# A change to a kernel

A Trainium2 kernel in Tile for eight cores. Each change is traced through the code before it is run; then its result is given, and at the end why.

## The inputs

From the reference program:

~~~python
kernel_name = 'mk_early_fusion_d1_tok_img1024_r4_6d58b0'
~~~

The reference program's inputs, by name, type and shape, before any split over the cores:

~~~text
x: bfloat16 [64, 3, 96, 96]
txt: bfloat16 [64, 32, 256]
L0_tok_W: bfloat16 [256, 768]
L0_tok_b: bfloat16 [256]
L0_tok_cls_token: bfloat16 [1, 1, 256]
L0_tok_pos_embedding: bfloat16 [1, 37, 256]
L0_attn_Wqkv: bfloat16 [256, 768]
L0_attn_bqkv: bfloat16 [768]
L0_attn_Wout: bfloat16 [256, 256]
L0_attn_bout: bfloat16 [256]
L0_ffn_wg: bfloat16 [256, 8]
L0_ffn_w1: bfloat16 [8, 256, 1024]
L0_ffn_b1: bfloat16 [8, 1024]
L0_ffn_w2: bfloat16 [8, 1024, 256]
L0_ffn_b2: bfloat16 [8, 256]
~~~

## The kernel

This version passes the check below. Parts that the changes do not touch are left out, as marked.

~~~python
import concourse.bass as bass
import concourse.tile as tile
from concourse import mybir
from concourse.libnrt import TRN2_NUM_CORES_PER_NODE, PhysicalAddress, get_dma_mask_from_physical, logical_to_physical_core_id
from concourse.masks import make_identity
from concourse.kernels.custom_comms.mesh import tile_mesh_allgather_device
F32 = mybir.dt.float32
BF = mybir.dt.bfloat16
U32 = mybir.dt.uint32
ALU = mybir.AluOpType
ACTF = mybir.ActivationFunctionType
AX = mybir.AxisListType
NT = 552
NTP = 640
E = 8
C = 192
CA = 128
CB = C - CA
CAP = 1104.0
GROUPS = [list(range(8))]
NP = [128, 128, 108, 108, 80]
def local_to_global():
    t = [[b * 69 + 37 + n for b in range(4 * i, 4 * i + 4) for n in range(32)] for i in range(2)]
    t += [[b * 69 + 1 + n for b in bs for n in range(36)] for bs in ((0, 1, 2), (3, 4, 5), (6, 7))]
    t[4] += [b * 69 for b in range(8)]
    return t
def input_shard_spec():
    s = (("core_a", "core_b", "hbm"), None, None)
    return {"x": s + (None,), "txt": s}
def kernel(tc, ins, outs):
    nc = tc.nc
    out = outs[0]
    x, txt = ins["x"], ins["txt"]
    pid = nc.vector.partition_id()
    nc.scalar.preload_act_table_set("natural_log_exp_and_others")
    with tc.sbuf_pool(name="const", bufs=1) as cp, tc.sbuf_pool(name="sb", bufs=1) as sb, \
            tc.tile_pool(name="dr", bufs=1, space=bass.MemoryType.DRAM) as dr, \
            tc.sbuf_pool(name="pP", bufs=2) as pPool:
        ea_cm = tc.sbuf_pool(name="ea", bufs=1)
        ea = ea_cm.__enter__()
        ET = mybir.EngineType
        ms = tc.manual_schedule(engines={ET.PE, ET.Activation, ET.DVE, ET.Pool})
        ms.__enter__()
        xs = [ea.tile([96, 768], BF, name=f"xs{c}") for c in range(3)]
        for c, eng in enumerate((nc.sync, nc.scalar, nc.sync)):
            eng.dma_start(out=xs[c][:], in_=x[:, c].rearrange("b (r s) w -> b r (s w)", s=8))
        Wn = ea.tile([128, 2, 768], BF, name="Wn")
        for c, eng in enumerate((nc.scalar, nc.sync)):
            eng.dma_start(out=Wn[:, c], in_=ins["L0_tok_W"][c * 128:c * 128 + 128, :])
        V = ea.tile([39, 256], BF, name="V")
        nc.scalar.dma_start(out=V[0:37], in_=ins["L0_tok_pos_embedding"][0])
        T = ea.tile([128, 2, 256], BF, name="T")
        nc.sync.dma_start(out=T[:], in_=txt.rearrange("(t b) n d -> (b n) t d", t=2))
        nc.scalar.dma_start(out=V[37:38], in_=ins["L0_tok_cls_token"][0])
        nc.sync.dma_start(out=V[38:39], in_=ins["L0_tok_b"].rearrange("(o d) -> o d", o=1))
        Wqkv = ea.tile([128, 2, 768], BF, name="Wqkv")
        nc.sync.dma_start(out=Wqkv[:], in_=ins["L0_attn_Wqkv"].rearrange("(c p) e -> p c e", p=128))
        bqkv = ins["L0_attn_bqkv"].rearrange("(o d) -> o d", o=1)
        bkv = ea.tile([1, 512], BF, name="bkv")
        nc.sync.dma_start(out=bkv[:], in_=bqkv[:, 256:768])
        Vb = ea.tile([33, 256], BF, name="Vb")
        nc.sync.dma_start(out=Vb[32:33], in_=bqkv[:, 0:256])
        nc.sync.dma_start(out=Vb[0:32], in_=ins["L0_ffn_b1"].rearrange("e (j d) -> (e j) d", j=4))
        boutB = ea.tile([128, 256], BF, name="boutB")
        nc.sync.dma_start(out=boutB[:], in_=ins["L0_attn_bout"][:].partition_broadcast(128))
        Wout = ea.tile([128, 2, 256], BF, name="Wout")
        nc.sync.dma_start(out=Wout[:], in_=ins["L0_attn_Wout"].rearrange("(c p) e -> p c e", p=128))
        wg = sb.tile([128, 2, 8], BF, name="wg")
        nc.sync.dma_start(out=wg[:], in_=ins["L0_ffn_wg"].rearrange("(c p) e -> p c e", p=128))
        b2 = sb.tile([8, 256], BF, name="b2")
        nc.sync.dma_start(out=b2[:], in_=ins["L0_ffn_b2"][:, :])
        w1 = [sb.tile([128, 2, 1024], BF, name=f"w1_{e}") for e in range(E)]
        w2 = [sb.tile([128, 8, 256], BF, name=f"w2_{e}") for e in range(E)]
        for e in range(E):
            nc.sync.dma_start(out=w1[e][:], in_=ins["L0_ffn_w1"][e].rearrange("(c p) h -> p c h", p=128))
            nc.sync.dma_start(out=w2[e][:], in_=ins["L0_ffn_w2"][e].rearrange("(c p) d -> p c d", p=128))
        gp = nc.gpsimd
        def iota(ap, pattern, base, mult=0):
            gp.iota(ap, pattern=pattern, base=base, channel_multiplier=mult, allow_small_or_imprecise_dtypes=True)
        ones = cp.tile([128, 512], BF, name="ones")
        nc.vector.memset(ones[:], 1.0)
        S = ea.tile([39, 3, 128], BF, name="S")
        nc.vector.memset(S[:], 0.0)
        eps = cp.tile([128, 1], F32, name="eps")
        nc.vector.memset(eps[:], 1e-5)
        avgf = cp.tile([128, 128], F32, name="avgf")
        nc.vector.memset(avgf[:], 1.0 / 256)
        onesf = cp.tile([1, 128], F32, name="onesf")
        nc.vector.memset(onesf[:], 1.0)
        ident = cp.tile([128, 128], BF, name="ident")
        make_identity(nc, ident[:])
        origc = cp.tile([128, 5], F32, name="origc")
        pv = cp.tile([128, 4], F32, name="pv")
        iota(pv[:, 0:1], [[0, 1]], 0, 1)
        gp.tensor_scalar(out=pv[:, 1:2], in0=pv[:, 0:1], scalar1=36.0, scalar2=33.0, op0=ALU.is_ge, op1=ALU.mult)
        gp.tensor_scalar(out=pv[:, 2:3], in0=pv[:, 0:1], scalar1=72.0, scalar2=None, op0=ALU.is_ge)
        gp.tensor_scalar(out=pv[:, 3:4], in0=pv[:, 0:1], scalar1=69.0, scalar2=-4968.0 - 415.0, op0=ALU.mult, op1=ALU.add)
        for t in range(2):
# ... lines 99 to 102 left out
        gp.tensor_tensor(out=pv[:, 3:4], in0=pv[:, 3:4], in1=pv[:, 2:3], op=ALU.mult)
        gp.tensor_scalar(out=pv[:, 2:3], in0=pv[:, 2:3], scalar1=33.0, scalar2=None, op0=ALU.mult)
        gp.tensor_tensor(out=pv[:, 3:4], in0=pv[:, 3:4], in1=pv[:, 1:2], op=ALU.add)
        gp.tensor_tensor(out=pv[:, 1:2], in0=pv[:, 1:2], in1=pv[:, 2:3], op=ALU.add)
# ... lines 107 to 109 left out
        iota69 = cp.tile([128, 8], F32, name="iota69")
        iota(iota69[:], [[69, 8]], 0)
        def pick(ap, pattern, base):
            gp.affine_select(out=ap, in_=ap, pattern=pattern, compare_op=ALU.not_equal, fill=1.0, base=base,
                             channel_multiplier=1)
# ... lines 115 to 120 left out
        identf = cp.tile([128, 128], F32, name="identf")
        gp.tensor_copy(out=identf[:], in_=ident[:])
        sel = cp.tile([128, 5, 8], F32, name="sel")
        sel2 = cp.tile([128, 5, 8], F32, name="sel2")
        def image_select():
            nc.vector.tensor_tensor(out=sel[:], in0=origc[:].unsqueeze(2).to_broadcast([128, 5, 8]),
                                    in1=iota69[:].unsqueeze(1).to_broadcast([128, 5, 8]), op=ALU.subtract)
            nc.vector.tensor_scalar(out=sel2[:], in0=sel[:], scalar1=69.0, scalar2=None, op0=ALU.is_lt)
            nc.vector.scalar_tensor_tensor(out=sel[:], in0=sel[:], scalar=0.0, in1=sel2[:], op0=ALU.is_ge, op1=ALU.mult)
        iotaN = ea.tile([128, NTP], F32, name="iotaN")
        origr = ea.tile([128, 5, 128], F32, name="origr")
        Perm = cp.tile([128, 5, NTP], BF, name="Perm")
        L = cp.tile([128, 5, NTP], BF, name="L")
        U = cp.tile([128, 128], BF, name="U")
        iotaC = cp.tile([128, C], BF, name="iotaC")
        iota8 = cp.tile([128, 8], F32, name="iota8")
        iotap = cp.tile([128, 2], F32, name="iotap")
        rmask = cp.tile([128, 8, 8], F32, name="rmask")
        def build_perm(i):
            gp.tensor_scalar(out=Perm[:, i], in0=iotaN[:], scalar1=origc[:, i:i + 1], scalar2=None, op0=ALU.is_equal)
        def routing_consts():
            gp.affine_select(out=U[:], in_=ones[:, 0:128], pattern=[[1, 128]], compare_op=ALU.is_gt, fill=0.0,
                             base=0, channel_multiplier=-1)
            iota(iotaC[:], [[1, C]], 0)
            iota(iota8[:], [[1, 8]], 0)
            for p0, p1, col, base in ((0, 128, 0, 0), (0, 64, 1, CA), (64, 128, 1, CA)):
                iota(iotap[p0:p1, col:col + 1], [[0, 1]], base, 1)
            gp.memset(rmask[:], 1.0)
            gp.affine_select(out=rmask[:], in_=rmask[:], pattern=[[1, 8], [-1, 8]], compare_op=ALU.is_gt,
                             fill=0.0, base=0, channel_multiplier=0)
        def build_L():
            gp.memset(origr[:], 2000.0)
            iota(origr[:, 0:2, :].rearrange("p t (b n) -> p (t b) n", b=4), [[69, 8], [1, 32]], 37)
            for j, nb in enumerate((3, 3, 2)):
                iota(origr[:, 2 + j, 0:36 * nb].rearrange("p (b n) -> p b n", b=nb), [[69, nb], [1, 36]], 1 + 207 * j)
            iota(origr[:, 4, 72:80], [[69, 8]], 0)
            for i in range(5):
                gp.tensor_scalar(out=L[:, i], in0=origr[:].rearrange("p j q -> p (j q)"), scalar1=origc[:, i:i + 1],
                                 scalar2=None, op0=ALU.is_gt)
        xq = ea.tile([96, 3, 6, 8, 16], BF, name="xq")
        xT = ea.tile([128, 3, 2, 288], BF, name="xT")
        Wt = ea.tile([128, 6, 256], BF, name="Wt")
        VT = sb.tile([128, 2, 33], F32, name="VT")
        wgf = sb.tile([128, 2, 8], F32, name="wgf")
        xnT = ea.tile([128, 2, NTP], BF, name="xnT")
        hres = ea.tile([128, 5, 256], F32, name="hres")
        kvw = ea.tile([128, 5, 256], BF, name="kvw")
        kn = sb.tile([128, 5], F32, name="kn")
        selrk = sb.tile([128, 5, 8], BF, name="selrk")
        qb = ea.tile([128, 2, NTP], BF, name="qb")
        sqq = ea.tile([128, 2, NTP], BF, name="sqq")
        qk = ea.tile([128, 2, NTP], BF, name="qk")
        nc.vector.memset(qk[:, :, 256:NTP], 0.0)
        h2 = ea.tile([128, 5, 256], F32, name="h2")
        h2b = sb.tile([128, 5, 256], BF, name="h2b")
        h2T = ea.tile([128, 5, 2, 128], F32, name="h2T")
        tm = sb.tile([128, 5, 256], BF, name="tm")
        wk_cm = tc.sbuf_pool(name="wk", bufs=5)
        wk = wk_cm.__enter__()
        def rsqrt(out_, in_, bias=None):
            nc.scalar.activation(out=out_, in_=in_, func=ACTF.Ln, **({} if bias is None else {"bias": bias}))
            nc.scalar.activation(out=out_, in_=out_, func=ACTF.Exp, scale=-0.5)
        with tc.psum_pool(name="ps", bufs=8) as pp:
            def ps(shape, dt, nm):
                return pp.tile(shape, dt, name=nm, tag="ps")
            def warm(k):
                w = ps([128, 512], F32, "warm")
                for _ in range(k):
                    nc.tensor.matmul(w[:], lhsT=ones[:, 0:128], rhs=ones[:], start=True, stop=True)
            def x_transpose(c, eng):
                xps = ps([128, 6, 96], BF, "xps")
                for w in range(6):
                    nc.tensor.transpose(xps[:, w, :], xq[:, c, w].rearrange("r s q -> r (s q)"), ident[0:96, 0:96])
                eng(out=xT[:, c].rearrange("p s (r w) -> p s r w", w=6), in_=xps[:].rearrange("p w (r s) -> p s r w", s=2))
            def w_transpose(c, h, eng):
                wps = ps([128, 3, 128], BF, "wps")
                for q in range(3):
                    nc.tensor.transpose(wps[:, q, :], Wn[:, c, (3 * h + q) * 128:(3 * h + q) * 128 + 128], ident[:])
                eng(out=Wt[:, 3 * h:3 * h + 3, c * 128:c * 128 + 128], in_=wps[:])
            hsrc = {0: T[:, 0, :], 1: T[:, 1, :]}
            st, mv, xn, kvp, qps = {}, {}, {}, {}, {}
            rsd = sb.tile([128, 5], F32, name="rsd")
            def patches(j):
                n = (108, 108, 72)[j]
                hps = ps([128, 256], F32, "hps")
                nc.tensor.matmul(hps[:], lhsT=S[:, j, :], rhs=V[:], start=True, stop=False, skip_group_check=True)
                for q in range(6):
                    nc.tensor.matmul(hps[0:n], lhsT=xT[:, q // 2, q % 2, 108 * j:108 * j + n], rhs=Wt[:, q, :],
                                     start=False, stop=(q == 5), skip_group_check=True)
                hsrc[2 + j] = hps[:]
            def ln_stats(i):
                st = wk.tile([128, 6], F32, name="st")
                nc.vector.bn_stats(out=st[:], in_=hsrc[i])
                mv[i] = wk.tile([128, 2], F32, name="mv")
                nc.vector.bn_aggr(out=mv[i][:], in_=st[:])
            def ln_rs(i):
                rsqrt(rsd[:, i:i + 1], mv[i][:, 1:2], eps[:])
            def ln_xn(i):
                xn[i] = wk.tile([128, 256], BF, name="xn")
                nc.vector.tensor_scalar(out=xn[i][:], in0=hsrc[i], scalar1=mv[i][:, 0:1], scalar2=rsd[:, i:i + 1],
                                        op0=ALU.subtract, op1=ALU.mult)
            def ln_transpose(i, eng):
                tps = ps([128, 2, 128], BF, "tps")
                for c in range(2):
                    nc.tensor.transpose(tps[:, c, :], xn[i][:, c * 128:c * 128 + 128], ident[:])
                eng(out=xnT[:, :, i * 128:i * 128 + 128], in_=tps[:])
            def residual(i):
                nc.vector.tensor_tensor(out=hres[:, i], in0=hsrc[i], in1=boutB[:], op=ALU.add)
            def kv_pe(i):
                kvp[i] = ps([128, 512], F32, "kvp")
                nc.tensor.matmul(kvp[i][:], lhsT=ones[0:1, 0:128], rhs=bkv[:], start=True, stop=False)
                for c in range(2):
                    nc.tensor.matmul(kvp[i][:], lhsT=xnT[:, c, i * 128:i * 128 + 128], rhs=Wqkv[:, c, 256:768],
                                     start=False, stop=(c == 1))
            def kv_post(i):
                ks = wk.tile([128, 256], BF, name="ks")
                nc.scalar.copy(out=ks[:], in_=kvp[i][:, 0:256])
                junk = wk.tile([128, 256], BF, name="junk")
                nc.scalar.activation(out=junk[:], in_=kvp[i][:, 0:256], func=ACTF.Square, accum_out=kn[:, i:i + 1])
                nc.vector.tensor_tensor(out=kvw[:, i], in0=ks[:], in1=kvp[i][:, 256:512], op=ALU.mult)
            def rk(i0, i1):
                rsqrt(kn[:, i0:i1], kn[:, i0:i1])
                nc.vector.tensor_tensor(out=selrk[:, i0:i1], in0=sel[:, i0:i1],
                                        in1=kn[:, i0:i1].unsqueeze(2).to_broadcast([128, i1 - i0, 8]), op=ALU.mult)
            def q_pe(t0, t1):
                for m in range(2):
                    qps[m] = ps([128, t1 - t0], F32, "qps")
                    for c in range(2):
                        nc.tensor.matmul(qps[m][:], lhsT=Wqkv[:, c, m * 128:m * 128 + 128], rhs=xnT[:, c, t0:t1],
                                         start=(c == 0), stop=(c == 1))
            def q_post(t0, t1):
                for m in range(2):
                    nc.vector.tensor_scalar(out=qb[:, m, t0:t1], in0=qps[m][:], scalar1=VT[:, m, 32:33], scalar2=None, op0=ALU.add)
                    nc.scalar.activation(out=sqq[:, m, t0:t1], in_=qps[m][:], func=ACTF.Square, bias=VT[:, m, 32:33])
# ... lines 255 to 320 left out
            for c in range(2):
                for i in range(5):
                    nc.tensor.matmul(kvT[:, c, :], lhsT=kvw[0:NP[i], i, c * 128:c * 128 + 128], rhs=selrk[0:NP[i], i],
                                     start=(i == 0 and c == 0), stop=(i == 4), skip_group_check=True)
            kvs = sb.tile([128, 2, 8], BF, name="kvs")
            vcopy(out=kvs[:], in_=kvT[:])
            qnp = ps([128, 5], F32, "qnp")
            for i in range(5):
                for c in range(2):
                    nc.tensor.matmul(qnp[:, i:i + 1], lhsT=sqq[:, c, i * 128:i * 128 + 128], rhs=ones[:, 0:1],
                                     start=(i == 0 and c == 0), stop=(c == 1), skip_group_check=True)
            rq = sb.tile([128, 5], F32, name="rq")
            rsqrt(rq[:], qnp[:])
            def times_kv(c, t0, b0, nb, n):
                f = lambda a: a[:, c, t0:t0 + nb * n].rearrange("p (b n) -> p b n", b=nb)
                nc.vector.tensor_tensor(out=f(qk), in0=f(qb), in1=kvs[:, c, b0:b0 + nb].unsqueeze(2).to_broadcast([128, nb, n]), op=ALU.mult)
# ... lines 337 to 340 left out
            wgr = sb.tile([128, 2, 8], F32, name="wgr")
            nc.scalar.copy(out=wgr[:], in_=wg[:])
            for c in range(2):
                nc.tensor.matmul(gps[:], lhsT=avgf[:], rhs=wgr[:, c], start=(c == 0), stop=(c == 1))
            ops_ = {}
            for i in range(5):
                ops_[i] = ps([128, 256], F32, "ops_")
                for c in range(2):
                    nc.tensor.matmul(ops_[i][:], lhsT=qk[:, c, i * 128:i * 128 + 128], rhs=Wout[:, c, :], start=(c == 0), stop=(c == 1))
            for i in range(5):
                nc.vector.scalar_tensor_tensor(out=h2[:, i], in0=ops_[i][:], scalar=rq[:, i:i + 1], in1=hres[:, i], op0=ALU.mult, op1=ALU.add)
                hps = ps([128, 2, 128], F32, "h2ps")
                for c in range(2):
                    nc.tensor.transpose(hps[:, c, :], h2[:, i, c * 128:c * 128 + 128], identf[:])
                nc.scalar.copy(out=h2T[:, i], in_=hps[:])
            for i in range(5):
                nc.scalar.copy(out=h2b[:, i], in_=h2[:, i])
            nc.vector.tensor_tensor(out=wgf[:], in0=wgr[:], in1=gps[:].unsqueeze(1).to_broadcast([128, 2, 8]), op=ALU.subtract)
            lps = ps([128, 5, 8], F32, "lps")
            for i in range(5):
                for c in range(2):
                    nc.tensor.matmul(lps[:, i, :], lhsT=h2T[:, i, c], rhs=wgf[:, c], start=(c == 0), stop=(c == 1))
            mv2 = sb.tile([128, 5, 2], F32, name="mv2")
            rs2 = sb.tile([128, 5], F32, name="rs2")
            for i in range(5):
                st2 = wk.tile([128, 6], F32, name="st")
# ... lines 367 to 369 left out
            nm = sb.tile([128, 5], F32, name="nm")
# ... lines 371 to 376 left out
            lg = sb.tile([128, 5, 8], F32, name="lg")
            vcopy(out=lg[:], in_=lps[:])
        wk_cm.__exit__(None, None, None)
        ea_cm.__exit__(None, None, None)
        with tc.psum_pool(name="ps2", bufs=1) as pp, tc.psum_pool(name="ps3", bufs=2) as pq, \
                tc.sbuf_pool(name="ff", bufs=2) as ff, tc.sbuf_pool(name="hP", bufs=4) as hP, \
                tc.sbuf_pool(name="tP", bufs=6) as tP, \
                tc.sbuf_pool(name="fin", bufs=1) as fin:
            def misc(shape):
                return pp.tile(shape, F32, name="misc", tag="misc")
            acc = pp.tile([128, 6, 256], F32, name="acc")
            l2g = local_to_global()
            for j in range(5):
                hit = [i for i in range(5) if any(t // 128 == j for t in l2g[i])]
                for n, i in enumerate(hit):
                    nc.tensor.matmul(acc[:, j, :], lhsT=Perm[0:NP[i], i, j * 128:j * 128 + 128], rhs=h2b[0:NP[i], i],
                                     start=(n == 0 and j % 2 == 0), stop=False, skip_group_check=True)
            mx = sb.tile([128, 5, 8], F32, name="mx")
            ix = sb.tile([128, 5, 8], U32, name="ix")
# ... lines 396 to 399 left out
            M = sb.tile([128, 5, 2, 8], BF, name="M")
            nc.vector.tensor_tensor(out=M[:], in0=iota8[:].unsqueeze(1).unsqueeze(1).to_broadcast([128, 5, 2, 8]),
                                    in1=ix[:, :, 0:2].unsqueeze(3).to_broadcast([128, 5, 2, 8]), op=ALU.is_equal)
            Ms = sb.tile([128, 5, 8], BF, name="Ms")
            nc.vector.tensor_tensor(out=Ms[:], in0=M[:, :, 0], in1=M[:, :, 1], op=ALU.add)
            rps = misc([128, 5, 8])
            for i in range(5):
                nc.tensor.matmul(rps[:, i, :], lhsT=U[:], rhs=Ms[:, i], start=(i == 0), stop=(i == 0), skip_group_check=True)
            for i in range(4):
                for j in range(i + 1, 5):
                    nc.tensor.matmul(rps[:, j, :], lhsT=ones[0:NP[i], 0:128], rhs=Ms[0:NP[i], i], start=False, stop=(i == j - 1), skip_group_check=True)
            big = sb.tile([128, 5, 8], F32, name="big")
            nc.vector.tensor_scalar(out=big[:], in0=Ms[:], scalar1=-1000.0, scalar2=1000.0, op0=ALU.mult, op1=ALU.add)
            sp = sb.tile([128, 5, 8], F32, name="sp")
            nc.vector.tensor_tensor(out=sp[:], in0=rps[:], in1=big[:], op=ALU.add)
            Mf = M[:].rearrange("p i k e -> p i (k e)")
            cps = pp.tile([1, 16], F32, name="yps", tag="yps")
            for i in range(5):
                nc.tensor.matmul(cps[:], lhsT=ones[0:NP[i], 0:1], rhs=Mf[0:NP[i], i], start=(i == 0), stop=(i == 4))
            def build_P(e):
                P = pPool.tile([128, 5, C], BF, name="P")
                for i in range(5):
                    nc.vector.tensor_scalar(out=P[:, i, :], in0=iotaC[:], scalar1=sp[:, i, e:e + 1], scalar2=None, op0=ALU.is_equal)
                return P
            Pe = {0: build_P(0)}
            every = sb.tile([1, 8, 16], F32, name="every")
            mine = sb.tile([1, 16], F32, name="mine")
            nc.vector.tensor_copy(out=mine[:], in_=cps[:])
            cnt = sb.tile([1, 9], F32, name="cnt")
            cnti = sb.tile([1, 9], mybir.dt.int32, name="cnti")
            def count():
                nc.vector.tensor_tensor(out=cnt[:, 0:8], in0=mine[:, 0:8], in1=mine[:, 8:16], op=ALU.add)
                nc.vector.tensor_reduce(out=cnt[:, 8:9], in_=cnt[:, 0:8], axis=AX.X, op=ALU.max)
                nc.vector.tensor_copy(out=cnti[:], in_=cnt[:])
            dl = sb.tile([128, 5, 8], F32, name="dl")
            nc.vector.tensor_tensor(out=dl[:], in0=mx[:], in1=mx[:, :, 0:1].to_broadcast([128, 5, 8]), op=ALU.subtract)
            nc.vector.tensor_tensor(out=dl[:], in0=dl[:], in1=rs2[:].unsqueeze(2).to_broadcast([128, 5, 8]), op=ALU.mult)
            ex = sb.tile([128, 5, 8], F32, name="ex")
            nc.scalar.activation(out=ex[:], in_=dl[:], func=ACTF.Exp)
            first_gelu = sb.tile([1, 1], F32, name="first_gelu")
            nc.scalar.activation(out=first_gelu[:], in_=ex[0:1, 0, 0:1], func=ACTF.Gelu)
            xg, hTs, yA, yC, PA, PC = {}, {}, {}, {}, {}, {}
            def mm(*a, **k):
                return lambda: nc.tensor.matmul(*a, **k)
            def gather(e):
                xps = pp.tile([128, 2, C], F32, name="xps")
                xg[e] = ff.tile([128, 2, C], BF, name="xg")
                for c in range(2):
                    for i in range(5):
                        yield mm(xps[:, c, :], lhsT=tm[0:NP[i], i, c * 128:c * 128 + 128], rhs=Pe[e][0:NP[i], i, :],
                                 start=(i == 0), stop=(i == 4))
                yield lambda: nc.vector.tensor_copy(out=xg[e][:], in_=xps[:])
            def layer1(e, hc):
                if hc == 0:
                    hTs[e] = hP.tile([128, 8, C], BF, name="hT")
                hps = pq.tile([128, C], F32, name="hps")
                for c in range(2):
                    nc.tensor.matmul(hps[:], lhsT=w1[e][:, c, hc * 128:hc * 128 + 128], rhs=xg[e][:, c, :],
                                     start=(c == 0), stop=(c == 1))
                r = e * 4 + hc // 2
                nc.scalar.activation(out=hTs[e][:, hc, :], in_=hps[:], func=ACTF.Gelu, bias=VT[:, hc % 2, r:r + 1])
            def layer2_own(e):
                yps = pp.tile([128, 256], F32, name="yps", tag="yps")
                for hc in range(8):
                    yield mm(yps[:], lhsT=hTs[e][:, hc, 0:CA], rhs=w2[e][:, hc, :], start=(hc == 0), stop=(hc == 7))
                yA[e] = sb.tile([128, 256], BF, name=f"yA{e}")
                yield lambda: nc.vector.tensor_copy(out=yA[e][:], in_=yps[:])
            def layer2_shared(p):
                yps = misc([128, 256])
                for hc in range(8):
                    for d in range(2):
                        yield mm(yps[64 * d:64 * d + 64], lhsT=hTs[2 * p + d][:, hc, CA:C], rhs=w2[2 * p + d][:, hc, :],
                                 start=(hc == 0), stop=(hc == 7), skip_group_check=True)
                yC[p] = sb.tile([128, 256], BF, name=f"yC{p}")
                yield lambda: nc.vector.tensor_copy(out=yC[p][:], in_=yps[:])
            def select(PT, p0, p1, col, e):
                nc.vector.scalar_tensor_tensor(out=PT[p0:p1], in0=spB[p0:p1, e, 0:NT], scalar=iotap[p0:p1, col:col + 1],
                                               in1=gB[p0:p1, e, 0:NT], op0=ALU.is_equal, op1=ALU.mult)
            def combine(PT, y):
                for i in range(5):
                    n = min(128, NT - 128 * i)
                    yield mm(acc[0:n, i, :], lhsT=PT[:, i * 128:i * 128 + n], rhs=y[:], start=False, stop=False,
                             skip_group_check=True)
            PTs = {}
            def select_own(e):
                PTs[e] = tP.tile([128, NT], BF, name="PT")
                yield lambda: select(PTs[e], 0, 128, 0, e)
            def select_shared(p):
                PTs["s", p] = tP.tile([128, NT], BF, name="PT")
                yield lambda: select(PTs["s", p], 0, 64, 1, 2 * p)
                yield lambda: select(PTs["s", p], 64, 128, 1, 2 * p + 1)
            def combine_own(e):
                yield from combine(PTs[e], yA[e])
            def combine_shared(p):
                yield from combine(PTs["s", p], yC[p])
            def run(*gens):
                for g in gens:
                    for f in g:
                        f()
            def row_bcast(src, nm, res):
                sbf = sb.tile([128, 5, 8], BF, name=nm + "b")
                nc.vector.tensor_copy(out=sbf[:], in_=src[:])
                rowT = sb.tile([8, NT], BF, name=nm + "T")
                for a, b in ((0, 276), (276, 552)):
                    tps = misc([8, 276])
                    for i in range(5):
                        yield mm(tps[:], lhsT=sbf[0:NP[i], i], rhs=Perm[0:NP[i], i, a:b], start=(i == 0), stop=(i == 4))
                    yield lambda: nc.vector.tensor_copy(out=rowT[:, a:b], in_=tps[:])
                dd = dr.tile([8, NT], BF, name=nm + "D")
                nc.sync.dma_start(out=dd[:], in_=rowT[:])
                bb = sb.tile([128, E, NT], BF, name=nm + "B")
                for e0, e1 in ((0, 2), (2, 8)):
                    nc.sync.dma_start(out=bb[:, e0:e1].rearrange("p e t -> p (e t)"),
                                      in_=dd[e0:e1].rearrange("e t -> (e t)").partition_broadcast(128))
                res.append((rowT, bb))
            spr, gr = [], []
            def ranks():
                kps = misc([128, 5, 16])
                for j in range(5):
                    for i in range(5):
                        yield mm(kps[:, j, :], lhsT=L[0:NP[i], i, j * 128:j * 128 + 128], rhs=Mf[0:NP[i], i],
                                 start=(i == 0 and j == 0), stop=(i == 4), skip_group_check=True)
                yield lambda: nc.vector.tensor_copy(out=rank[:].rearrange("p i k e -> p i (k e)"), in_=kps[:])
            rank = sb.tile([128, 5, 2, 8], F32, name="rank")
            gather0 = gather(0)
            run(gather0)
            tile_mesh_allgather_device(tc, every[:], mine[:], "R p f -> S p R f", replica_groups=GROUPS)
            Pe[1] = build_P(1)
            def step(e, n, *gens):
                rest = (f for g in gens for f in g)
                for hc in range(8):
                    layer1(e, hc)
                    for _ in range(-(-n // 8)):
                        f = next(rest, None)
                        if f is not None:
                            f()
                for f in rest:
                    f()
            def extra_unit(e, base):
                so = fin.tile([128, 5], F32, name="so")
                nc.vector.tensor_scalar(out=so[:], in0=sp[:, :, e], scalar1=float(base), scalar2=None, op0=ALU.subtract)
                P = pPool.tile([128, 5, C], BF, name="P")
                Pg = pPool.tile([128, 5, C], BF, name="P")
                for i in range(5):
                    nc.vector.tensor_scalar(out=P[:, i, 0:128], in0=iotaC[:, 0:128], scalar1=so[:, i:i + 1], scalar2=None, op0=ALU.is_equal)
                    nc.vector.tensor_scalar(out=Pg[:, i, 0:128], in0=iotaC[:, 0:128], scalar1=so[:, i:i + 1],
                                            scalar2=g[:, i, e:e + 1], op0=ALU.is_equal, op1=ALU.mult)
                xps = pp.tile([128, 2, C], F32, name="xps")
                xo = ff.tile([128, 2, C], BF, name="xg")
                for c in range(2):
                    for i in range(5):
                        nc.tensor.matmul(xps[:, c, 0:128], lhsT=tm[0:NP[i], i, c * 128:c * 128 + 128],
                                         rhs=P[0:NP[i], i, 0:128], start=(i == 0), stop=(i == 4))
                nc.vector.tensor_copy(out=xo[:, :, 0:128], in_=xps[:, :, 0:128])
                hT = hP.tile([128, 8, C], BF, name="hT")
                for hc in range(8):
                    hps = pq.tile([128, C], F32, name="hps")
                    for c in range(2):
                        nc.tensor.matmul(hps[:, 0:128], lhsT=w1[e][:, c, hc * 128:hc * 128 + 128], rhs=xo[:, c, 0:128],
                                         start=(c == 0), stop=(c == 1))
                    r = e * 4 + hc // 2
                    nc.scalar.activation(out=hT[:, hc, 0:128], in_=hps[:, 0:128], func=ACTF.Gelu, bias=VT[:, hc % 2, r:r + 1])
                yps = pp.tile([128, 256], F32, name="yps", tag="yps")
                for hc in range(8):
                    nc.tensor.matmul(yps[:], lhsT=hT[:, hc, 0:128], rhs=w2[e][:, hc, :], start=(hc == 0), stop=(hc == 7))
                y = fin.tile([128, 256], BF, name="yo")
                nc.vector.tensor_copy(out=y[:], in_=yps[:])
                PT = tP.tile([128, NT], BF, name="PT")
                for a in (0, 276):
                    pps = misc([128, 276])
                    for i in range(5):
                        nc.tensor.matmul(pps[:], lhsT=Pg[0:NP[i], i, 0:128], rhs=Perm[0:NP[i], i, a:a + 276], start=(i == 0), stop=(i == 4))
                    nc.vector.tensor_copy(out=PT[:, a:a + 276], in_=pps[:])
                run(combine(PT, y))
            def biases():
                for i in range(5):
                    n = min(128, NT - 128 * i)
                    yield mm(acc[0:n, i, :], lhsT=gr[0][0][:, i * 128:i * 128 + n], rhs=b2[:], start=False, stop=False,
                             skip_group_check=True)
            def delayed(fn):
                yield fn
            def capacity():
                mymask = cp.tile([128, 8], F32, name="mymask")
                nc.vector.tensor_copy(out=mymask[:], in_=rmask[:].rearrange("p q r -> p (q r)")[:, bass.ds(pid * 8, 8)])
                evp = misc([128, 128])
                nc.tensor.matmul(evp[:], lhsT=onesf[:], rhs=every[:].rearrange("p r f -> p (r f)"), start=True, stop=True)
                ev = sb.tile([128, 8, 16], F32, name="ev")
                nc.vector.tensor_copy(out=ev[:].rearrange("p r f -> p (r f)"), in_=evp[:])
                evm = sb.tile([128, 8, 16], F32, name="evm")
                nc.vector.tensor_tensor(out=evm[:], in0=ev[:], in1=mymask[:].unsqueeze(2).to_broadcast([128, 8, 16]), op=ALU.mult)
                base = sb.tile([128, 2, 8], F32, name="base")
                nc.vector.tensor_reduce(out=base[:].rearrange("p k e -> p (k e)"), in_=evm[:].rearrange("p r f -> p f r"), axis=AX.X, op=ALU.add)
                t1 = sb.tile([128, 8], F32, name="t1")
                nc.vector.tensor_reduce(out=t1[:], in_=ev[:, :, 0:8].rearrange("p r f -> p f r"), axis=AX.X, op=ALU.add)
                nc.vector.tensor_tensor(out=base[:, 1], in0=base[:, 1], in1=t1[:], op=ALU.add)
                gk = sb.tile([128, 5, 2, 8], F32, name="gk")
                for k in range(2):
                    nc.vector.tensor_tensor(out=gk[:, :, k], in0=rank[:, 0:5, k],
                                            in1=base[:, k:k + 1].to_broadcast([128, 5, 8]), op=ALU.add)
                    nc.vector.scalar_tensor_tensor(out=gk[:, :, k], in0=gk[:, :, k], scalar=CAP, in1=M[:, 0:5, k], op0=ALU.is_lt, op1=ALU.mult)
                    nc.vector.tensor_tensor(out=gk[:, :, k], in0=gk[:, :, k],
                                            in1=gv[:, :, k:k + 1].to_broadcast([128, 5, 8]), op=ALU.mult)
                g = sb.tile([128, 5, 8], F32, name="g")
                nc.vector.tensor_tensor(out=g[:], in0=gk[:, :, 0], in1=gk[:, :, 1], op=ALU.add)
                return g
            def cap_gen():
                gl.append(capacity())
                yield lambda: None
            gl = []
            step(0, 23, gather(1), row_bcast(sp, "sp", spr))
            spB = spr[0][1]
            Pe[2] = build_P(2)
            count()
            z = sb.tile([128, 5], F32, name="z")
            nc.vector.tensor_reduce(out=z[:], in_=ex[:], axis=AX.X, op=ALU.add)
            s2 = sb.tile([128, 5], F32, name="s2")
# ... lines 616 to 618 left out
            gv = sb.tile([128, 5, 2], F32, name="gv")
            nc.vector.tensor_tensor(out=gv[:], in0=ex[:, :, 0:2], in1=s2[:].unsqueeze(2).to_broadcast([128, 5, 2]), op=ALU.mult)
            step(1, 46, gather(2), layer2_own(0), ranks())
            Pe[3] = build_P(3)
            step(2, 39, gather(3), layer2_own(1), cap_gen(), layer2_shared(0))
            g = gl[0]
            Pe[4] = build_P(4)
            step(3, 32, gather(4), row_bcast(g, "g", gr), layer2_own(2))
            gB = gr[0][1]
            Pe[5] = build_P(5)
            step(4, 42, gather(5), layer2_own(3), layer2_shared(1), biases())
            Pe[6] = build_P(6)
            most = nc.values_load(cnti[0:1, 8:9], engines=[ET.PE, ET.Activation, ET.DVE], min_val=0, max_val=2 * NT)
            step(5, 23, gather(6), layer2_own(4), select_own(0), select_own(1), select_shared(0))
            Pe[7] = build_P(7)
            step(6, 47, gather(7), layer2_own(5), combine_own(0), layer2_shared(2), select_own(2), select_own(3),
                 combine_own(1), combine_shared(0))
            step(7, 32, select_shared(1), layer2_own(6), combine_own(2), select_own(4), combine_own(3), select_own(5),
                 combine_shared(1), select_shared(2))
            run(combine_own(4), layer2_own(7), select_own(6), select_own(7), combine_own(5), layer2_shared(3),
                select_shared(3), combine_shared(2), combine_own(6), combine_own(7), combine_shared(3))
            ms.__exit__(None, None, None)
            with tc.If(most > C):
                for e in range(E):
                    extra_unit(e, C)
                with tc.If(most > C + 128):
                    for e in range(E):
                        extra_unit(e, C + 128)
                        extra_unit(e, C + 256)
            ob = fin.tile([128, 5, 256], BF, name="ob")
            for i in range(5):
                (scopy if i % 2 else vcopy)(out=ob[:, i, :], in_=acc[:, i, :])
            allo = fin.tile([128, 8, 1280], BF, name="allo")
            nc.gpsimd.memset(allo[:], 0.0)
            flat = ob[:].rearrange("p i d -> p (i d)")
            with tc.collective(replica_groups=GROUPS, shared_outs=[allo[:]], sems=8) as cc:
                for arm in tc.SwitchCoreId([mybir.EngineType.Pool], n=TRN2_NUM_CORES_PER_NODE):
                    r = arm.logical % 8
                    dst = logical_to_physical_core_id(arm.logical - r)
                    if r:
                        pa = PhysicalAddress.from_phys(dst)
                        cc.remote_dma(allo[:, r, :], flat, remote_sem=cc.sems[r], pid=pa.pnc, routing_id=pa.rid,
                                      dma_engine_mask=get_dma_mask_from_physical(arm.pa.phys, dst))
                    else:
                        cc.wait_entry_barrier(synchronizes=[allo[:]])
                        for s in range(1, 8):
                            m = get_dma_mask_from_physical(logical_to_physical_core_id(arm.logical + s), dst)
                            cc.wait_inc(cc.sems[s], bin(m).count("1"), acquire=[allo[:, s, :]])
            of = out.rearrange("b t d -> (b t) d")
            for r in range(8):
                eng = nc.sync if r % 2 == 0 else nc.scalar
                av = allo[:, r, :].rearrange("p (i d) -> p i d", i=5) if r else ob
                eng.dma_start(out=of[r * NT:r * NT + 512].rearrange("(i p) d -> p i d", p=128), in_=av[:, 0:4, :])
                eng.dma_start(out=of[r * NT + 512:r * NT + NT], in_=av[0:40, 4, :])
~~~

## The check

Each version is built for the chip and then run in the instruction-level simulator with its race detector on. The run must end, and the outputs must be finite and agree with the reference within bounds. A version can fail by a data race, a semaphore race, a deadlock, NaN or inf, wrong values, a read of memory that it has not written, or a refusal by the build. The simulator fills memory that was never written with NaN and refuses most reads of bytes that still belong to an earlier tile. Tile gives a tile its slot at its first write; tiles of one tag take their slots in the order in which the code first writes them, while other ready work may be reordered; a deadlock over slots is found when the kernel is built.

## Change 1, to the kernel above

~~~diff
--- before.py
+++ after.py
@@ -35,7 +35,7 @@
     nc.scalar.preload_act_table_set("natural_log_exp_and_others")
     with tc.sbuf_pool(name="const", bufs=1) as cp, tc.sbuf_pool(name="sb", bufs=1) as sb, \
             tc.tile_pool(name="dr", bufs=1, space=bass.MemoryType.DRAM) as dr, \
-            tc.sbuf_pool(name="pP", bufs=2) as pPool:
+            tc.sbuf_pool(name="pP", bufs=3) as pPool:
         ea_cm = tc.sbuf_pool(name="ea", bufs=1)
         ea = ea_cm.__enter__()
         ET = mybir.EngineType
@@ -384,12 +384,14 @@
                 tc.sbuf_pool(name="fin", bufs=1) as fin:
             def misc(shape):
                 return pp.tile(shape, F32, name="misc", tag="misc")
-            acc = pp.tile([128, 6, 256], F32, name="acc")
+            accs = [pp.tile([128, 2, 256], F32, name=f"acc{b}") for b in range(3)]
+            def acc(j, n=128):
+                return accs[j // 2][0:n, j % 2, :]
             l2g = local_to_global()
             for j in range(5):
                 hit = [i for i in range(5) if any(t // 128 == j for t in l2g[i])]
                 for n, i in enumerate(hit):
-                    nc.tensor.matmul(acc[:, j, :], lhsT=Perm[0:NP[i], i, j * 128:j * 128 + 128], rhs=h2b[0:NP[i], i],
+                    nc.tensor.matmul(acc(j), lhsT=Perm[0:NP[i], i, j * 128:j * 128 + 128], rhs=h2b[0:NP[i], i],
                                      start=(n == 0 and j % 2 == 0), stop=False, skip_group_check=True)
             mx = sb.tile([128, 5, 8], F32, name="mx")
             ix = sb.tile([128, 5, 8], U32, name="ix")
@@ -416,12 +418,12 @@
             cps = pp.tile([1, 16], F32, name="yps", tag="yps")
             for i in range(5):
                 nc.tensor.matmul(cps[:], lhsT=ones[0:NP[i], 0:1], rhs=Mf[0:NP[i], i], start=(i == 0), stop=(i == 4))
+            Pe = {}
             def build_P(e):
-                P = pPool.tile([128, 5, C], BF, name="P")
+                Pe[e] = pPool.tile([128, 5, C], BF, name="P")
                 for i in range(5):
-                    nc.vector.tensor_scalar(out=P[:, i, :], in0=iotaC[:], scalar1=sp[:, i, e:e + 1], scalar2=None, op0=ALU.is_equal)
-                return P
-            Pe = {0: build_P(0)}
+                    nc.vector.tensor_scalar(out=Pe[e][:, i, :], in0=iotaC[:], scalar1=sp[:, i, e:e + 1], scalar2=None, op0=ALU.is_equal)
+            build_P(0)
             every = sb.tile([1, 8, 16], F32, name="every")
             mine = sb.tile([1, 16], F32, name="mine")
             nc.vector.tensor_copy(out=mine[:], in_=cps[:])
@@ -475,11 +477,10 @@
             def select(PT, p0, p1, col, e):
                 nc.vector.scalar_tensor_tensor(out=PT[p0:p1], in0=spB[p0:p1, e, 0:NT], scalar=iotap[p0:p1, col:col + 1],
                                                in1=gB[p0:p1, e, 0:NT], op0=ALU.is_equal, op1=ALU.mult)
-            def combine(PT, y):
-                for i in range(5):
+            def combine(PT, y, tiles=range(5)):
+                for i in tiles:
                     n = min(128, NT - 128 * i)
-                    yield mm(acc[0:n, i, :], lhsT=PT[:, i * 128:i * 128 + n], rhs=y[:], start=False, stop=False,
-                             skip_group_check=True)
+                    yield mm(acc(i, n), lhsT=PT[:, i * 128:i * 128 + n], rhs=y[:], start=False, stop=False, skip_group_check=True)
             PTs = {}
             def select_own(e):
                 PTs[e] = tP.tile([128, NT], BF, name="PT")
@@ -524,7 +525,7 @@
             gather0 = gather(0)
             run(gather0)
             tile_mesh_allgather_device(tc, every[:], mine[:], "R p f -> S p R f", replica_groups=GROUPS)
-            Pe[1] = build_P(1)
+            build_P(1)
             def step(e, n, *gens):
                 rest = (f for g in gens for f in g)
                 for hc in range(8):
@@ -536,22 +537,18 @@
                 for f in rest:
                     f()
             def extra_unit(e, base):
-                so = fin.tile([128, 5], F32, name="so")
+                so, P, Pg, xo, hT, y, PT = extra
                 nc.vector.tensor_scalar(out=so[:], in0=sp[:, :, e], scalar1=float(base), scalar2=None, op0=ALU.subtract)
-                P = pPool.tile([128, 5, C], BF, name="P")
-                Pg = pPool.tile([128, 5, C], BF, name="P")
                 for i in range(5):
                     nc.vector.tensor_scalar(out=P[:, i, 0:128], in0=iotaC[:, 0:128], scalar1=so[:, i:i + 1], scalar2=None, op0=ALU.is_equal)
                     nc.vector.tensor_scalar(out=Pg[:, i, 0:128], in0=iotaC[:, 0:128], scalar1=so[:, i:i + 1],
                                             scalar2=g[:, i, e:e + 1], op0=ALU.is_equal, op1=ALU.mult)
                 xps = pp.tile([128, 2, C], F32, name="xps")
-                xo = ff.tile([128, 2, C], BF, name="xg")
                 for c in range(2):
                     for i in range(5):
                         nc.tensor.matmul(xps[:, c, 0:128], lhsT=tm[0:NP[i], i, c * 128:c * 128 + 128],
                                          rhs=P[0:NP[i], i, 0:128], start=(i == 0), stop=(i == 4))
                 nc.vector.tensor_copy(out=xo[:, :, 0:128], in_=xps[:, :, 0:128])
-                hT = hP.tile([128, 8, C], BF, name="hT")
                 for hc in range(8):
                     hps = pq.tile([128, C], F32, name="hps")
                     for c in range(2):
@@ -562,9 +559,7 @@
                 yps = pp.tile([128, 256], F32, name="yps", tag="yps")
                 for hc in range(8):
                     nc.tensor.matmul(yps[:], lhsT=hT[:, hc, 0:128], rhs=w2[e][:, hc, :], start=(hc == 0), stop=(hc == 7))
-                y = fin.tile([128, 256], BF, name="yo")
                 nc.vector.tensor_copy(out=y[:], in_=yps[:])
-                PT = tP.tile([128, NT], BF, name="PT")
                 for a in (0, 276):
                     pps = misc([128, 276])
                     for i in range(5):
@@ -574,7 +569,7 @@
             def biases():
                 for i in range(5):
                     n = min(128, NT - 128 * i)
-                    yield mm(acc[0:n, i, :], lhsT=gr[0][0][:, i * 128:i * 128 + n], rhs=b2[:], start=False, stop=False,
+                    yield mm(acc(i, n), lhsT=gr[0][0][:, i * 128:i * 128 + n], rhs=b2[:], start=False, stop=False,
                              skip_group_check=True)
             def delayed(fn):
                 yield fn
@@ -605,10 +600,15 @@
             def cap_gen():
                 gl.append(capacity())
                 yield lambda: None
+            obs = [fin.tile([128, 2, 256], BF, name=f"ob{b}") for b in range(3)]
+            allo = [fin.tile([128, 8, 2, 256], BF, name=f"allo{b}") for b in range(2)] + [fin.tile([40, 8, 256], BF, name="allo2")]
+            for b in range(3):
+                nc.gpsimd.memset(allo[b][:], 0.0)
             gl = []
+            build_P(2)
             step(0, 23, gather(1), row_bcast(sp, "sp", spr))
             spB = spr[0][1]
-            Pe[2] = build_P(2)
+            build_P(3)
             count()
             z = sb.tile([128, 5], F32, name="z")
             nc.vector.tensor_reduce(out=z[:], in_=ex[:], axis=AX.X, op=ALU.add)
@@ -619,54 +619,66 @@
             gv = sb.tile([128, 5, 2], F32, name="gv")
             nc.vector.tensor_tensor(out=gv[:], in0=ex[:, :, 0:2], in1=s2[:].unsqueeze(2).to_broadcast([128, 5, 2]), op=ALU.mult)
             step(1, 46, gather(2), layer2_own(0), ranks())
-            Pe[3] = build_P(3)
+            build_P(4)
             step(2, 39, gather(3), layer2_own(1), cap_gen(), layer2_shared(0))
             g = gl[0]
-            Pe[4] = build_P(4)
+            build_P(5)
             step(3, 32, gather(4), row_bcast(g, "g", gr), layer2_own(2))
             gB = gr[0][1]
-            Pe[5] = build_P(5)
+            build_P(6)
             step(4, 42, gather(5), layer2_own(3), layer2_shared(1), biases())
-            Pe[6] = build_P(6)
+            build_P(7)
             most = nc.values_load(cnti[0:1, 8:9], engines=[ET.PE, ET.Activation, ET.DVE], min_val=0, max_val=2 * NT)
-            step(5, 23, gather(6), layer2_own(4), select_own(0), select_own(1), select_shared(0))
-            Pe[7] = build_P(7)
-            step(6, 47, gather(7), layer2_own(5), combine_own(0), layer2_shared(2), select_own(2), select_own(3),
-                 combine_own(1), combine_shared(0))
-            step(7, 32, select_shared(1), layer2_own(6), combine_own(2), select_own(4), combine_own(3), select_own(5),
-                 combine_shared(1), select_shared(2))
-            run(combine_own(4), layer2_own(7), select_own(6), select_own(7), combine_own(5), layer2_shared(3),
-                select_shared(3), combine_shared(2), combine_own(6), combine_own(7), combine_shared(3))
-            ms.__exit__(None, None, None)
-            with tc.If(most > C):
+            step(5, 23, gather(6), select_own(0), layer2_own(4), select_own(1), select_shared(0))
+            step(6, 47, gather(7), select_own(2), combine_own(0), layer2_own(5), combine_own(1), select_shared(1),
+                 layer2_shared(2), select_own(3), combine_shared(0))
+            step(7, 32, select_own(4), combine_own(2), layer2_own(6), select_own(5), combine_own(3), combine_shared(1),
+                 select_shared(2), select_own(6))
+            extra = [fin.tile([128] + sh, dt, name=f"extra{i}") for i, (sh, dt) in enumerate(
+                (([5], F32), ([5, 128], BF), ([5, 128], BF), ([2, 128], BF), ([8, 128], BF), ([256], BF), ([NT], BF)))]
+            with tc.If(most > C, preferred_fallthrough_block=False):
                 for e in range(E):
                     extra_unit(e, C)
                 with tc.If(most > C + 128):
                     for e in range(E):
                         extra_unit(e, C + 128)
                         extra_unit(e, C + 256)
-            ob = fin.tile([128, 5, 256], BF, name="ob")
-            for i in range(5):
-                (scopy if i % 2 else vcopy)(out=ob[:, i, :], in_=acc[:, i, :])
-            allo = fin.tile([128, 8, 1280], BF, name="allo")
-            nc.gpsimd.memset(allo[:], 0.0)
-            flat = ob[:].rearrange("p i d -> p (i d)")
-            with tc.collective(replica_groups=GROUPS, shared_outs=[allo[:]], sems=8) as cc:
+            run(layer2_shared(3), layer2_own(7), select_shared(3), select_own(7))
+            for b in range(3):
+                tiles = range(2 * b, min(2 * b + 2, 5))
+                for p in (("s", 2), 4, 5, 6, ("s", 3), 7):
+                    run(combine(PTs[p], yA[p] if p in yA else yC[p[1]], tiles))
+                n = 128 if b < 2 else 40
+                k = len(tiles)
+                (scopy if b == 1 else vcopy)(out=obs[b][0:n, 0:k], in_=accs[b][0:n, 0:k])
+            ms.__exit__(None, None, None)
+            with tc.collective(replica_groups=GROUPS, shared_outs=[a[:] for a in allo], sems=3) as cc:
                 for arm in tc.SwitchCoreId([mybir.EngineType.Pool], n=TRN2_NUM_CORES_PER_NODE):
                     r = arm.logical % 8
                     dst = logical_to_physical_core_id(arm.logical - r)
                     if r:
                         pa = PhysicalAddress.from_phys(dst)
-                        cc.remote_dma(allo[:, r, :], flat, remote_sem=cc.sems[r], pid=pa.pnc, routing_id=pa.rid,
-                                      dma_engine_mask=get_dma_mask_from_physical(arm.pa.phys, dst))
+                        for b in range(3):
+                            to = allo[b][:, r].rearrange("p i d -> p (i d)") if b < 2 else allo[b][:, r]
+                            frm = obs[b][:].rearrange("p i d -> p (i d)") if b < 2 else obs[b][0:40, 0]
+                            cc.remote_dma(to, frm, remote_sem=cc.sems[b], pid=pa.pnc, routing_id=pa.rid,
+                                          dma_engine_mask=get_dma_mask_from_physical(arm.pa.phys, dst))
                     else:
-                        cc.wait_entry_barrier(synchronizes=[allo[:]])
-                        for s in range(1, 8):
-                            m = get_dma_mask_from_physical(logical_to_physical_core_id(arm.logical + s), dst)
-                            cc.wait_inc(cc.sems[s], bin(m).count("1"), acquire=[allo[:, s, :]])
-            of = out.rearrange("b t d -> (b t) d")
-            for r in range(8):
-                eng = nc.sync if r % 2 == 0 else nc.scalar
-                av = allo[:, r, :].rearrange("p (i d) -> p i d", i=5) if r else ob
-                eng.dma_start(out=of[r * NT:r * NT + 512].rearrange("(i p) d -> p i d", p=128), in_=av[:, 0:4, :])
-                eng.dma_start(out=of[r * NT + 512:r * NT + NT], in_=av[0:40, 4, :])
+                        cc.wait_entry_barrier(synchronizes=[a[:] for a in allo])
+                        inc = sum(bin(get_dma_mask_from_physical(logical_to_physical_core_id(arm.logical + s), dst)).count("1")
+                                  for s in range(1, 8))
+                        for b in range(3):
+                            cc.wait_inc(cc.sems[b], inc, acquire=[allo[b][:]])
+            of = out.rearrange("b t d -> (b t) d").rearrange("(r t) d -> r t d", r=8)
+            for b in range(3):
+                if b < 2:
+                    dst = of[:, 256 * b:256 * b + 256].rearrange("r (i p) d -> p r i d", p=128)
+                    nc.sync.dma_start(out=dst[:, 0], in_=obs[b][:])
+                    for r in range(1, 8, 2):
+                        nc.scalar.dma_start(out=dst[:, r], in_=allo[b][:, r])
+                        if r < 7:
+                            nc.sync.dma_start(out=dst[:, r + 1], in_=allo[b][:, r + 1])
+                else:
+                    dst = of[:, 512:552].rearrange("r p d -> p r d")
+                    nc.sync.dma_start(out=dst[:, 0], in_=obs[b][0:40, 0])
+                    nc.scalar.dma_start(out=dst[:, 1:8], in_=allo[b][:, 1:8])
~~~

### Trace

1. Hunks in order.
 - `pPool` goes from two to three slots of [128, 5, 192] bf16, 1920 B each.
 - `acc` (one tile, three banks) becomes `accs`, three tiles [128, 2, 256] F32, reached by `acc(j, n)`.
 - `build_P` stores into `Pe[e]`.
 - `combine` gains `tiles`.
 - `extra_unit` takes seven tiles from `extra` instead of `pPool`, `ff`, `hP`, `tP` and `fin`.
 - `biases` uses `acc(i, n)`.
 - `obs`, `allo` and the memsets of `allo` move before step 0, split in three.
 - `build_P(2)` to `build_P(7)` come one step earlier.
 - The order of selects and combines in steps 5 to 7 changes. The `If` moves inside the manual schedule, ahead of the last layer-2 work. The last combines go bank by bank.
 - The collective uses three semaphores and three remote DMAs per sender.
 - The output DMAs are reshaped.

2. PSUM. `accs[b]` is 2·256·4 = 2048 B, one bank, three in all. `misc` 1, `yps` 1, `xps` (2·192·4 = 1536 B) 1, `hps` 2 slots. The total is 8, as before (6·256·4 = 6144 B was three). It fits exactly.

3. Accumulate bits. For j=0, `start=(n == 0 and j % 2 == 0)` clears bank 0 and writes columns 0..255. For j=1 no start is given, and columns 256..511 have clear bits, so the first hit overwrites and later ones add. j=2 and j=3 repeat this in bank 1; j=4 starts bank 2. The Trainium skill's PSUM page gives this idiom: only the first matmul in the bank clears, and groups with disjoint columns overwrite where the bit is clear. All j run on the one PE queue before any combine. `acc(i, n)` with n=40 for i=4 stays inside `accs[2][0:40, 0, :]`. Sound.

4. P slots. First writes run in the order 0, 1, 2, then 3 after step 0. P3 takes P0's slot, whose last reader is `gather(0)`, run before the allgather. P4, after step 1, takes P1's slot, read by `gather(1)` in step 0. P7, after step 4, takes P4's, read by `gather(4)` in step 3. Is any `Pe[e]` read before it exists? `gather(2)` starts in step 1 and `build_P(2)` precedes step 0; `gather(7)` is in step 6 and `build_P(7)` precedes step 5. No slot waits on a later reader.

5. `tP` with six slots. First writes: own0, own1, s0 (step 5); own2, s1, own3 (step 6); own4, own5, s2, own6 (step 7); s3, own7 after the `If`. The seventh, own4, is the first item of step 7 and needs own0's slot, freed by `combine_own(0)` in step 6. own5 needs own1 (`combine_own(1)`, step 6). s2 needs s0 (`combine_shared(0)`, end of step 6). own6 needs own2 (`combine_own(2)`, earlier in step 7). s3 needs own3 and own7 needs s1, both combined in step 7. At the end six live: own4, own5, s2, own6, s3, own7. Could the extra unit ask for a seventh? It no longer uses `tP`; its PT is `extra6`. No cycle.

6. Is every contribution added exactly once? Step 6 combines own0, own1, s0. Step 7 combines own2, own3, s1. The final loop lists `("s", 2), 4, 5, 6, ("s", 3), 7`. That is eight own and four shared. `yA[p] if p in yA else yC[p[1]]` turns ("s", 2) into `yC[2]`, since the tuple is no key of `yA`. Per bank, tiles are 0-1, 2-3 and 4. Complete.

7. Are the y operands ready? `yA[4]` is from step 5, `yA[5]` and `yC[2]` from step 6, `yA[6]` from step 7, and `yC[3]`, `yA[7]` from the `run` after the `If`. The earlier combines use yA0 to yA3 and yC0, yC1, all finished by step 4. No key is missing.

8. `hP`, four slots. hT7, first written in step 7, needs hT3, read by `layer2_own(3)` and `layer2_shared(1)` in step 4. hT6 and hT7 stay live across the `If` because `layer2_shared(3)` and `layer2_own(7)` now follow it. An `hT` taken from `hP` inside `extra_unit` would have needed a held slot, but it is `extra4`, so this closes. `yps` and `misc` are used in the `If` too: the earlier `yps` is `layer2_own(6)` in step 7, the earlier `misc` `layer2_shared(2)` in step 6, each with its copy issued. `xps` was last `gather(7)`, copied in step 6.

9. `extra` shapes: so [128,5] F32, P and Pg [128,5,128], xo [128,2,128], hT [128,8,128], y [128,256], PT [128,552]. Every slice ends at 128, and PT is filled by halves 0..276 and 276..552. Each is written before it is read in a unit. Reuse across units is ordered by tracked dependencies. If the branch is not taken, nothing reads them. Can the branch run before `cnti`? `values_load` is still before step 5, with PE, Activation and DVE, the engines `extra_unit` uses.
 The `If` inside `manual_schedule` and the keyword `preferred_fallthrough_block` are builder behaviour no printed line settles; no fault follows from them here.

10. Copies out. Bank 0's copy (DVE) follows its combines while PE works in bank 1; bank 1's copy is on ACT. The Trainium skill states that a collision needs the same bank and quadrant, and the tiles are separate banks. `obs[2]` is written only at [0:40, 0:1], and its readers use `obs[2][0:40, 0]`. `scopy` and `vcopy` are in left-out lines but existed before. No unwritten byte is read.

11. Space. `fin` was 20+512+2560+20480 = 23572 B. Now: obs 3072, allo 2·8192+4096 = 20480, extra 20+1280+1280+512+2048+512+1104 = 6756; 30308 in all. With `pPool` the growth is about 8.7 KB per partition. The weights take 64 KB, the two broadcasts about 17.3 KB, and the printed remainder is tens of KB, far from 208 KiB. The early phase grows by only 1920 B.

12. Early memsets of `allo` sit on Pool after the allgather code and write SBUF; the tile reuse of `ea` bytes is tracked. No later local write of `allo` exists. They are listed in `shared_outs`, so the collective's entry handshake covers them as it did one memset of one tile.

13. Semaphores. Each of seven senders issues b = 0, 1, 2, with `remote_sem=cc.sems[b]`. Core 0 waits for `inc`, the sum of the seven mask counts, per semaphore. Could the wait pass with one sender's bytes missing? The DMA page warns that two DMAs sharing a semaphore fill each other's counts at an intermediate value. Here the value awaited is the full total, and no other increment goes to that semaphore, so all engines of all senders must have arrived. Does the 40-partition DMA give fewer increments than its mask count? The page says SWDGE posts from all 16 engines whatever the shape; for a masked remote DMA the Trainium skill does not say. This is the main remaining count risk.

14. Remote shapes: b<2, [128, 512] to [128, 512]; b=2, [40, 256] to [40, 256]. Slot r of each `allo` has a single sender. Core 0's slot is memset and never output.

15. Output. `dst` for b<2 is [128, 8, 2, 256]. r=0 comes from `obs[b]`; r = 1, 3, 5, 7 on scalar; r = 2, 4, 6 on sync. For b=2, `dst[:, 1:8]` is [40, 7, 256], matching `allo[2][:, 1:8]`. Rows 0..255, 256..511 and 512..551 are covered once. The reads follow the collective's `acquire`.

16. No fault was met. The riskiest new access is the read of `allo[b]` under a semaphore shared by seven senders, closed by `cc.wait_inc(cc.sems[b], inc, acquire=[allo[b][:]])` with the full sum. The branch inside the manual schedule is the remaining unknown. The forecast is that the version passes.

Verdict before the run: it passes the check (chance of passing: 73 in 100).

### Result

The version passed the check.

## Why change 1 passed

A near version deadlocked:

~~~text
concourse.bass_interp.DeadlockException: Deadlock detected!
Tile hT_1519 (needed by I-1491, BassTileConditionalBlock from kernel.py::643) is waiting for a slot of tag 'hT' (without tag= or offset=, a tile's tag is its name) of pool 'hP' (bufs=4); only 2 of that tag's slots are held (by hT_1325, hT_1423), but this control-flow block can't start until as many are free as its body uses.
If the tiles on a line above must be live at the same time, raise bufs= for their tag or give some of them another tag.
Core 0, ins I-3678, InstMatmult from kernel.py::445 deadlocked waiting for instruction I-2209, InstMatmult from kernel.py::572 to start in instruction I-3678
[cut]
~~~

From that version to this one (the hunks that bear on the fault; 2 others are left out):

~~~diff
--- before.py
+++ after.py
@@ -538,8 +538,6 @@
                     f()
             def extra_unit(e, base):
-                so = fin.tile([128, 5], F32, name="so")
+                so, P, Pg, xo, hT, y, PT = extra
                 nc.vector.tensor_scalar(out=so[:], in0=sp[:, :, e], scalar1=float(base), scalar2=None, op0=ALU.subtract)
-                P = pPool.tile([128, 5, C], BF, name="P")
-                Pg = pPool.tile([128, 5, C], BF, name="P")
                 for i in range(5):
                     nc.vector.tensor_scalar(out=P[:, i, 0:128], in0=iotaC[:, 0:128], scalar1=so[:, i:i + 1], scalar2=None, op0=ALU.is_equal)
@@ -553,5 +550,4 @@
                                          rhs=P[0:NP[i], i, 0:128], start=(i == 0), stop=(i == 4))
                 nc.vector.tensor_copy(out=xo[:, :, 0:128], in_=xps[:, :, 0:128])
-                hT = hP.tile([128, 8, C], BF, name="hT")
                 for hc in range(8):
                     hps = pq.tile([128, C], F32, name="hps")
@@ -641,4 +635,6 @@
             step(7, 32, select_own(4), combine_own(2), layer2_own(6), select_own(5), combine_own(3), combine_shared(1),
                  select_shared(2), select_own(6))
+            extra = [fin.tile([128] + sh, dt, name=f"extra{i}") for i, (sh, dt) in enumerate(
+                (([5], F32), ([5, 128], BF), ([5, 128], BF), ([2, 128], BF), ([8, 128], BF), ([256], BF), ([NT], BF)))]
             with tc.If(most > C, preferred_fallthrough_block=False):
                 for e in range(E):
~~~

The place most easily broken is the `tc.If`, moved ahead of the last layer-2 work. At that point hT6 and hT7 are still live: `run(layer2_shared(3), layer2_own(7), ...)` reads `hTs[6]` and `hTs[7]` after the branch.

The near version still had `hT = hP.tile([128, 8, C], BF, name="hT")` inside `extra_unit`. The message gives the rule: a control-flow block cannot start until as many slots of a tag are free as its body uses. It names tag 'hT' of pool 'hP' (bufs=4), with two slots held, by hT_1325 and hT_1423 (likely hT6 and hT7). A PE matmul waits for one inside the block. The holders' last readers come after the block in the code, and inside the manual schedule PE keeps that order, so the wait closes on itself. Two slots were free and were not enough, so the body's need must exceed two.

The passing version unpacks `so, P, Pg, xo, hT, y, PT = extra`, seven `fin` tiles allocated outside the block, so the body takes nothing from `hP`, `tP`, `ff` or `pPool`. It still takes `xps`, `hps`, `yps` and `misc` in PSUM, whose earlier readers are issued before the branch.

In the kernel before the change `extra_unit` did use `hP`, but the `If` stood after `layer2_own(7)` and `layer2_shared(3)`, so no `hT` had a reader beyond it.

The trace in hindsight. The forecast was right. Step 8 decided it: it saw hT6 and hT7 live across the `If` and closed the doubt with `extra4`; step 5 did the same for PT.

Step 7 holds: `layer2_own(3)` and `layer2_shared(1)` end in step 4, and the combines of steps 6 and 7 need only yA0 to yA3, yC0 and yC1.

Step 9 left `preferred_fallthrough_block` and the `If` inside the manual schedule open; the pass settles that they build and run. Step 13 left the 40-partition count open; the simulator accepts it, while on a chip it is not run. Step 10 rested on left-out `scopy` and `vcopy`, step 11 on a partial total.

To carry over. When a Tile `If` is moved ahead of work that still reads earlier tiles, list the tags its body allocates from and check that enough slots of each are free without that later work.
